# A change to a kernel

A Trainium2 kernel in raw Bass. Each change is traced through the code before it is run; then its result is given, and at the end why.

## The inputs

From the reference program:

~~~python
kernel_name = 'mk_macaron_d1_jaxref_r8_4f3afa'
~~~

The reference program's inputs, by name, type and shape:

~~~text
L0_attn_hidden_states: float32 [4, 256, 512]
L0_attn_Wq: float32 [512, 4096]
L0_attn_Wk: float32 [512, 1024]
L0_attn_Wv: float32 [512, 1024]
L0_attn_Wo: float32 [4096, 512]
L0_ffn_W: float32 [512, 512]
L0_ffn_lora_A: float32 [32, 512]
L0_ffn_lora_B: float32 [512, 32]
L0_ffn_magnitude: float32 [512]
~~~

## The kernel

This version passes the check below. Parts that the changes do not touch are left out, as marked.

~~~python
from contextlib import ExitStack
import concourse.bass as bass
from concourse import mybir
P = 128
B, N, HID = 4, 256, 512
H, KVH, D, W = 32, 8, 128, 64
R = 32
GRP = H // KVH
HEADS = GRP + 1
KT = HID // P
TOK = B * N // P
TT = N // P
NB = N // W
QW = GRP * D
UNITS = KVH * B
EPS = 1e-5
GATE_NORM = 16.0
MOST = 85.0 * GATE_NORM
FAR = -1.0e30
BIG = 3.0e38
F32 = mybir.dt.float32
F32R = mybir.dt.float32r
BF16 = mybir.dt.bfloat16
ALU = mybir.AluOpType
ACT = mybir.ActivationFunctionType
AX_X = mybir.AxisListType.X
KEYS = 5
DQ = KEYS * P
DSTEP = DQ + N
LIN_KEYS = (0, 1, 3, 4)
STATE_KEYS = 2
C_COS, C_SIN, C_WIN, C_LIN, C_ID, C_ONE = 0, TT * D, 2 * TT * D, 2 * TT * D + 3 * P, 2 * TT * D + 5 * P, 2 * TT * D + 6 * P
C_ALL = C_ONE + N
SPLIT_AT = ((0,), (1,), (2, 3), ())
WIN_OF_BLOCK = (0, 1, 2, 1)
def layer_program(nc, hs, wq, wk, wv, wo, fw, la, lb, mag, consts, out):
    ctx = ExitStack()
    with ctx:
        def sb(name, shape, dt=F32):
            return ctx.enter_context(nc.sbuf_tensor(name, shape, dt))
        def sem(name):
            return ctx.enter_context(nc.semaphore(name))
        def sems(name, n=2):
            return [sem(f"{name}{i}") for i in range(n)]
# ... lines 45 to 53 left out
        fwt = sb("fwt", [P, KT, HID])
# ... lines 55 to 66 left out
        G = sb("G", [P, N])
# ... lines 68 to 106 left out
        bank = [ctx.enter_context(nc.psum_tensor(f"bank{i}", [P, 512], F32)) for i in range(8)]
# ... lines 108 to 114 left out
        lb_turned, lb_copied, ba_made, eff_made = sem("lb_turned"), sem("lb_copied"), sem("ba_made"), sem("eff_made")
        squared, rooted, scaled_c, eff_scaled = sem("squared"), sem("rooted"), sem("scaled_c"), sem("eff_scaled")
        fwt_turned, fwt_copied = sem("fwt_turned"), sem("fwt_copied")
        fw_hi_ready, fw_lo_ready = sem("fw_hi_ready"), sem("fw_lo_ready")
# ... lines 119 to 144 left out
        out_made, out_added = sems("out_made"), sems("out_added")
        def over_units(eng, step):
            for b in range(B):
                step(0, b, first=b == 0, last=False)
            with eng.Fori(1, KVH - 1, 2) as g:
                for b in range(B):
                    step(g, b, first=False, last=False, odd=True)
                for b in range(B):
                    step(g + 1, b, first=False, last=False)
            for b in range(B):
                step(KVH - 1, b, first=False, last=b == B - 1, odd=True, last_group=True)
        block = ctx.enter_context(nc.Block())
        @block.sync
        def _(sp):
            sp.dma_start(cst[:, :], consts).then_inc(cst_in, 16)
            sp.dma_start(lb_sb, lb.rearrange("(c p) r -> p c r", p=P)).then_inc(lora_in, 16)
            sp.dma_start(la_sb, la).then_inc(lora_in, 16)
            sp.dma_start(fwt[:, :, :], fw.rearrange("(c p) i -> p c i", p=P)).then_inc(fw_in, 16)
            sp.dma_start(magc[:, :], mag).then_inc(fw_in, 16)
            for i in range(TOK):
                sp.dma_start(x[:, i, :], hs[i * P:(i + 1) * P, :]).then_inc(x_in[i], 16)
            def load_chunk(g, k):
                s = k % 2
                rows = slice(k * P, (k + 1) * P)
                sp.dma_start(w_raw[s][:, 0:QW], wq[rows, bass.ds(g * QW, QW)]).then_inc(w_in[s], 16)
                sp.dma_start(w_raw[s][:, QW:QW + D], wk[rows, bass.ds(g * D, D)]).then_inc(w_in[s], 16)
                sp.dma_start(w_raw[s][:, QW + D:], wv[rows, bass.ds(g * D, D)]).then_inc(w_in[s], 16)
# ... lines 172 to 193 left out
        def _(pe):
            def three(dst, a_hi, a_lo, b_hi, b_lo, start, stop):
                pe.matmul(dst, a_hi, b_hi, start=start, stop=False)
                pe.matmul(dst, a_hi, b_lo, start=False, stop=False)
                return pe.matmul(dst, a_lo, b_hi, start=False, stop=stop)
            def turn_norm(r, i):
                pe.wait_ge(xn_made[r], i + 1)
                if i >= 2:
                    pe.wait_ge(xt_lo_made[r], i - 1)
                for k in range(KT):
                    t = pe.transpose(norm_bank[r][i % 2][:, k * P:(k + 1) * P], xn[r % 2][i % 2][:, k * P:(k + 1) * P],
                                     ident)
                t.then_inc(xn_turned[r], 1)
            def ffn(f):
                i, second = f % TOK, f // TOK
                pe.wait_ge(xt_hi_made[2 * second], i + 1)
                pe.wait_ge(xt_lo_made[2 * second], i + 1)
                if i >= 2:
                    pe.wait_ge(ffn_added, f - 1)
                for k in range(KT):
                    if i == 0:
                        pe.wait_ge(fw_hi_ready, second * KT + k + 1)
                        pe.wait_ge(fw_lo_ready, second * KT + k + 1)
                    cols = slice(i * P, (i + 1) * P)
                    mm = three(score_bank[f % 2][:, :], xt_hi[:, k, cols], xt_lo[:, k, cols],
                               ff_hi[second][:, k, :], ff_lo[second][:, k, :], k == 0, k == KT - 1)
                mm.then_inc(ffn_made, 1)
            pe.wait_ge(cst_in, 16)
            pe.wait_ge(lora_in, 32)
            for c in range(KT):
                t = pe.transpose(bank[0][0:R, c * P:(c + 1) * P], lb_sb[:, c, :], ident)
            t.then_inc(lb_turned, 1)
            pe.wait_ge(lb_copied, 1)
            for c in range(KT):
                pe.matmul(bank[4 + c][:, :], lbT[:, c * P:(c + 1) * P], la_sb, start=True, stop=True).then_inc(ba_made, 1)
            for c in range(KT):
                pe.wait_ge(eff_scaled, c + 1)
                for k in range(KT):
                    t = pe.transpose(bank[k][:, c * P:(c + 1) * P], eff[:, c, k * P:(k + 1) * P], ident)
                t.then_inc(fwt_turned, 1)
            for i in range(TOK + 2):
                if i < TOK:
                    turn_norm(0, i)
                if i == 3:
                    pe.wait_ge(fwt_copied, KT)
                if 0 <= i - 1 < TOK:
                    ffn(i - 1)
                if 0 <= i - 4 < TOK - TT:
                    turn_norm(1, i - 4)
            def project(u, b, tile, wpar, new_weights, first=False):
                if new_weights is not None:
                    pe.wait_ge(w_hi_ready, new_weights)
                    pe.wait_ge(w_lo_ready, new_weights)
                i = b * TT + tile
                cols = slice(i * P, (i + 1) * P)
                if first:
                    pe.wait_ge(xt_hi_made[1], tile + 1)
                    pe.wait_ge(xt_lo_made[1], tile + 1)
                if first and tile == 0:
                    pass
                elif tile == 0:
                    pe.wait_ge(kraw_copied, u)
                else:
                    pe.wait_ge(q_copied[0], u + 1)
                for k in range(KT):
                    mm = three(q_bank[:, :], xt_hi[:, k, cols], xt_lo[:, k, cols],
                               w_hi[wpar][:, k, 0:QW], w_lo[wpar][:, k, 0:QW], k == 0, k == KT - 1)
                mm.then_inc(q_made[tile], 1)
                if tile == 0 and not first:
                    pe.wait_ge(kr_copied, u)
                if tile == 1 and not first:
                    pe.wait_ge(ks_copied, u)
                if tile == 1 and first:
                    pe.wait_ge(kv_copied[0], u + 1)
                for k in range(KT):
                    mm = three(kv_bank[:, 0:2 * D], xt_hi[:, k, cols], xt_lo[:, k, cols],
                               w_hi[wpar][:, k, QW:], w_lo[wpar][:, k, QW:], k == 0, k == KT - 1)
                mm.then_inc(kv_made[tile], 1)
            def output(u, b, wo_count, between=None):
                if b == 0:
                    pe.wait_ge(wo_hi_ready, wo_count)
                    pe.wait_ge(wo_lo_ready, wo_count)
                for tile in range(TT):
                    pe.wait_ge(o_ready[tile], u + 1)
                    for h in range(GRP):
                        pe.matmul(score_bank[tile][:, :], o_r[:, tile, h, :], wo_hi[:, h, :], start=h == 0, stop=False)
                        mm = pe.matmul(score_bank[tile][:, :], o_r[:, tile, h, :], wo_lo[:, h, :], start=False,
                                       stop=h == GRP - 1)
                    mm.then_inc(out_made[tile], 1)
                    if tile == 0 and between:
                        between()
            for tile in range(TT):
                project(0, 0, tile, 0, KT if tile == 0 else None, first=True)
                turn_norm(1, TOK - TT + tile)
            for i in range(TT, TOK):
                pe.wait_ge(xt_hi_made[1], i + 1)
                pe.wait_ge(xt_lo_made[1], i + 1)
            def step(g, b, first, last, odd=False, last_group=False):
                u = g * B + b
                par = int(odd)
                nb, npar = (b + 1, par) if b + 1 < B else (0, 1 - par)
                vu = v[b % 2]
                pe.wait_ge(kv_copied[0], u + 1)
                pe.wait_ge(kv_copied[1], u + 1)
                for tile in range(TT):
                    t = pe.transpose(q_bank[:, tile * P:(tile + 1) * P], qk[tile][:, GRP, :], ident)
# ... lines 300 to 305 left out
                for tile in range(TT):
# ... lines 307 to 310 left out
                    t.then_inc(qr_turned[tile], 1)
                if not last:
                    project(u + 1, nb, 0, npar, (g + 2) * KT if b == B - 1 else None)
                for half in range(2):
                    pe.wait_ge(qr_copied[half], u + 1)
                    if not (isinstance(u, int) and u < 2):
                        pe.wait_ge(out_added[half], u - 1)
                    for n in (2 * half, 2 * half + 1):
                        for hp in range(2):
                            r = (n * 2 + hp) % 4
                            q = qrT[:, n, 2 * hp:2 * hp + 2, :].rearrange("p h t -> p (h t)")
                            if n == 2:
                                pe.matmul(score_bank[1][:, r * P:r * P + W], q, krT[:, 2 * W:3 * W], start=True, stop=True)
                                mm = pe.matmul(score_bank[1][:, r * P + W:(r + 1) * P], q, krT[:, W:2 * W],
                                               start=True, stop=True)
                            else:
                                mm = pe.matmul(score_bank[half][:, r * P:(r + 1) * P], q, krT[:, half * P:(half + 1) * P],
                                               start=True, stop=True)
                    mm.then_inc(scored[half], 1)
                for tile in range(TT):
# ... lines 331 to 333 left out
                    t.then_inc(es_turned[tile], 1)
                if last:
                    pe.wait_ge(kr_copied, u + 1)
                else:
                    pe.wait_ge(kv_copied[0], u + 2)
                for tile in range(TT):
                    t = pe.transpose(kv_bank[:, tile * P:(tile + 1) * P], es[tile][:, GRP, :], ident)
                t.then_inc(ks_turned, 1)
                if not last:
                    project(u + 1, nb, 1, npar, None)
                pe.wait_ge(kg_made, u + 1)
                for half in range(2):
# ... lines 346 to 348 left out
                    for n in (2 * half, 2 * half + 1):
                        for hp in range(2):
                            r = (n * 2 + hp) % 4
                            mm = pe.matmul(lin_bank[half][:, r * P:(r + 1) * P],
                                           qg[:, n, 2 * hp:2 * hp + 2, :].rearrange("p h t -> p (h t)"),
                                           kg[:, LIN_KEYS[n], :], start=True, stop=True)
                    mm.then_inc(lin_made[half], 1)
                pe.transpose(turn_bank[0][:, 0:P], kg[:, STATE_KEYS, :], ident).then_inc(k2_turned, 1)
                def make_state():
                    pe.wait_ge(k2_copied, u + 1)
                    pe.matmul(turn_bank[1][:, 0:D], k2[:, :], vu[:, 0, :], start=True, stop=True).then_inc(state_made, 1)
                pe.wait_ge(masked[0], u + 1)
                pe.wait_ge(masked[1], u + 1)
                if first:
                    make_state()
                else:
                    pb = (b - 1) % B
                    output(u - 1, pb, (g + 1) * GRP if pb == 0 else None, make_state)
                pe.wait_ge(state_copied, u + 1)
                for half in range(2):
# ... lines 369 to 372 left out
                for n, half_cols in ((2, slice(0, 2 * P)), (3, slice(2 * P, 4 * P))):
                    pe.matmul(lin_bank[1][:, half_cols], state[:, n - 2, :],
                              qg[:, n, :, :], start=n == 2, stop=False, skip_group_check=True)
                pe.wait_ge(m_copied[0], u + 1)
                pe.matmul(lin_bank[0][:, :], vu[:, 0, :], mT[:, 0:4, :], start=True, stop=True).then_inc(pv_made[0], 1)
                pe.wait_ge(m_copied[1], u + 1)
                pe.wait_ge(v_mixed, u + 1)
                pe.matmul(lin_bank[1][:, 0:2 * P], vmix[:, :], mT[:, 4:6, :], start=False, stop=False, skip_group_check=True)
                pe.matmul(lin_bank[1][:, 2 * P:4 * P], vu[:, 1, :], mT[:, 6:8, :], start=False, stop=True,
                          skip_group_check=True).then_inc(pv_made[1], 1)
            over_units(pe, step)
            for tile in range(TT):
                pe.wait_ge(m_copied[tile], UNITS)
                turn_norm(2, tile)
            for tile in range(TT):
                pe.wait_ge(out_added[tile], UNITS - 1)
            output(UNITS - 1, B - 1, None)
            for tile in range(TT):
                pe.wait_ge(out_added[tile], UNITS)
            for i in range(TOK):
                if i + TT < TOK:
                    turn_norm(2, i + TT)
                ffn(TOK + i)
        @block.scalar
        def _(act):
            def root(r, i, n=1):
                act.wait_ge(eps_added[r], i + n)
                act.activation(dev[:, i:i + n], meanvar[:, i:i + n, 1], ACT.Sqrt).then_inc(dev_made[r], n)
            def copy_norm(r, i):
                act.wait_ge(xn_turned[r], i + 1)
                if r == 1:
                    act.wait_ge(ffn_made, i + 1)
                act.activation(xt_hi[:, :, i * P:(i + 1) * P],
                               norm_bank[r][i % 2][:, :].rearrange("p (k t) -> p k t", k=KT),
                               ACT.Copy).then_inc(xt_hi_made[r], 1)
            def split_chunk(g, k, par):
                act.wait_ge(w_in[k % 2], (g * 2 + (k // 2 + 1)) * 48)
                act.activation(w_hi[par][:, k, :], w_raw[k % 2][:, :], ACT.Copy).then_inc(w_hi_ready, 1)
            act.wait_ge(lb_turned, 1)
            act.activation(lbT, bank[0][0:R, :], ACT.Copy).then_inc(lb_copied, 1)
            for c in range(KT):
                act.wait_ge(eff_made, c + 1)
                if c >= 2:
                    act.wait_ge(squared, c - 1)
                act.activation(squares[c % 2], eff[:, c, :], ACT.Square, accum_out=norm2[:, c:c + 1]).then_inc(squared, 1)
            act.wait_ge(squared, KT)
            act.activation(colscale[:, :], norm2[:, :], ACT.Sqrt).then_inc(rooted, 1)
            for i in range(0, TOK, TOK // 2):
                root(0, i, TOK // 2)
            for k in range(KT):
                if k < 2:
                    split_chunk(0, k, 0)
            act.wait_ge(fwt_turned, KT)
            for k in range(KT):
                act.activation(ff_hi[0][:, k, :], bank[k][:, :], ACT.Copy).then_inc(fw_hi_ready, 1)
            for i in range(TOK + 2):
                if i < TOK:
                    copy_norm(0, i)
                if i == 1:
                    for k in range(KT):
                        act.wait_ge(fw_lo_ready, k + 1)
                        act.activation(fwt[:, k, :], bank[k][:, :], ACT.Copy).then_inc(fwt_copied, 1)
                if 0 <= i - 2 < TOK:
                    root(1, i - 2)
                if i in (1, 2):
                    split_chunk(0, i + 1, 0)
                if 0 <= i - 4 < TOK - TT:
                    copy_norm(1, i - 4)
            def split_wo(g, h):
                act.wait_ge(wo_in, (g + 1) * 16)
                if not (isinstance(g, int) and g == 0):
                    act.wait_ge(out_made[1], g * B)
                act.activation(wo_hi[:, h, :], wo_raw[:, h, :], ACT.Copy).then_inc(wo_hi_ready, 1)
            def copy_projected(u, upar, tile, first=False):
                act.wait_ge(q_made[tile], u + 1)
                if not first:
                    act.wait_ge(rotated[tile], u)
                    act.wait_ge(es_made[tile], u)
                act.activation(qk[tile][:, 0:GRP, :].rearrange("p h d -> p (h d)"), q_bank[:, :], ACT.Copy)\
                   .then_inc(q_copied[tile], 1)
                act.wait_ge(kv_made[tile], u + 1)
                if not first:
                    act.wait_ge(kraw_turned, u)
                act.activation(qk[tile][:, GRP, :], kv_bank[:, 0:D], ACT.Copy)
                if not (isinstance(u, int) and u < 2):
                    act.wait_ge(pv_made[1], u - 1)
                    act.wait_ge(v_mixed, u - 1)
                act.activation(v[upar][:, tile, :], kv_bank[:, D:2 * D], ACT.Copy).then_inc(kv_copied[tile], 1)
            def exp_projected(u, tile, first=False):
                act.wait_ge(max_made[tile], u + 1)
                act.wait_ge(q_copied[tile], u + 1)
                act.wait_ge(kv_copied[tile], u + 1)
                if not first:
                    act.wait_ge(es_turned[tile], u)
                    act.wait_ge(ks_turned, u)
                    act.wait_ge(es_recip[tile], u)
                for h in range(HEADS):
                    a = act.activation(es[tile][:, h, :], qk[tile][:, h, :], ACT.Exp, bias=nmax[tile][:, h:h + 1],
                                       accum_out=esum[tile][:, h:h + 1])
                a.then_inc(es_made[tile], 1)
            act.preload_act_table_set("natural_log_exp_and_others")
            for tile in range(TT):
                copy_projected(0, 0, tile, first=True)
                copy_norm(1, TOK - TT + tile)
            for tile in range(TT):
                exp_projected(0, tile, first=True)
            def step(g, b, first, last, odd=False, last_group=False):
                u = g * B + b
                par = int(odd)
                act.wait_ge(kraw_turned, u + 1)
                if not first:
                    act.wait_ge(logs_made, u)
                act.activation(krawT[:, :], q_bank[:, 0:N], ACT.Copy).then_inc(kraw_copied, 1)
                act.wait_ge(kr_turned, u + 1)
                if not first:
                    act.wait_ge(scored[1], u)
                act.activation(krT[:, :], kv_bank[:, 0:N], ACT.Copy).then_inc(kr_copied, 1)
                act.wait_ge(abs_made, u + 1)
                act.activation(lnk[:, :], lnk[:, :], ACT.Exp).then_inc(kexp_made, 1)
                for tile in range(TT):
# ... lines 493 to 495 left out
                    act.activation(qrT[:, 2 * tile:2 * tile + 2, :, :].rearrange("p n h t -> p h n t"),
                                   turn_bank[tile][:, :].rearrange("p (h n t) -> p h n t", h=GRP, n=2), ACT.Copy)\
                       .then_inc(qr_copied[tile], 1)
                    if tile == 0:
                        act.wait_ge(kexp_made, u + 1)
                        act.activation(lnk[:, :], lnk[:, :], ACT.Ln, bias=1.0).then_inc(kln_made, 1)
                if b == 1:
                    split_wo(g, 0)
                if not last:
                    copy_projected(u + 1, (b + 1) % 2, 0)
                act.wait_ge(dec_bounded, u + 1)
                act.activation(dec[:, :], dec[:, :], ACT.Exp, scale=1.0 / GATE_NORM).then_inc(gates_made, 1)
# ... lines 508 to 511 left out
                if not first:
                    act.wait_ge(kg_made, u)
                act.activation(ksT[:, :], kv_bank[:, 0:N], ACT.Copy).then_inc(ks_copied, 1)
                if not last:
                    exp_projected(u + 1, 0)
                for half in range(2):
# ... lines 518 to 521 left out
                    a.then_inc(e_made[half], 1)
                if not last:
                    copy_projected(u + 1, (b + 1) % 2, 1)
                act.wait_ge(k2_turned, u + 1)
                if not first:
                    act.wait_ge(state_made, u)
                act.activation(k2[:, :], turn_bank[0][:, 0:D], ACT.Copy).then_inc(k2_copied, 1)
                if not last_group:
                    for k in SPLIT_AT[b]:
                        split_chunk(g + 1, k, 1 - par)
                act.wait_ge(state_made, u + 1)
                act.wait_ge(gates_made, u + 1)
                if not first:
                    act.wait_ge(pv_made[1], u)
                act.activation(state[:, 0, :], turn_bank[1][:, 0:D], ACT.Copy)
                act.activation(state[:, 1, :], turn_bank[1][:, 0:D], ACT.Copy, scale=dec[:, DSTEP:DSTEP + 1])\
                   .then_inc(state_copied, 1)
                for half in range(2):
                    act.wait_ge(m_turned[half], u + 1)
                    if not first:
                        act.wait_ge(pv_made[half], u)
                    act.activation(mT[:, 4 * half:4 * half + 4, :].rearrange("p r q -> p (r q)"), turn_bank[half][:, :],
                                   ACT.Copy).then_inc(m_copied[half], 1)
                if not last:
                    exp_projected(u + 1, 1)
                if last_group:
                    act.activation(ff_hi[1][:, b, :], fwt[:, b, :], ACT.Copy).then_inc(fw_hi_ready, 1)
                for half in range(2):
                    act.wait_ge(pv_made[half], u + 1)
                    if not first:
                        act.wait_ge(o_ready[half], u)
                    act.activation(o_bf[:, half, :, :].rearrange("p h (n t) -> p h n t", n=2),
                                   lin_bank[half][:, :].rearrange("p (n h t) -> p h n t", n=2, h=GRP),
                                   ACT.Copy, scale=0.5).then_inc(o_copied[half], 1)
            over_units(act, step)
            root(2, 0, TOK - TT)
            for i in range(TOK):
                if i == TT:
                    for tile in range(TT):
                        root(2, TOK - TT + tile)
                copy_norm(2, i)
        @block.vector
        def _(dve):
            def statistics(r, i):
                if r == 0:
                    dve.wait_ge(x_in[i], 16)
                elif r == 1:
                    dve.wait_ge(ffn_added, i + 1)
                elif i >= TOK - TT:
                    dve.wait_ge(out_added[i % TT], UNITS)
                dve.bn_stats(stat[:, i, :], x[:, i, :]).then_inc(stats_made[r], 1)
                dve.wait_ge(stats_made[r], i + 1)
                if r >= 1:
                    dve.wait_ge(xn_made[r - 1], i + 1)
                dve.bn_aggr(meanvar[:, i, :], stat[:, i, :]).then_inc(aggregated[r], 1)
                dve.wait_ge(aggregated[r], i + 1)
                dve.tensor_scalar(meanvar[:, i, 1:2], meanvar[:, i, 1:2], EPS, None, ALU.add).then_inc(eps_added[r], 1)
            def invert_dev(r, i, n=1):
                dve.wait_ge(dev_made[r], i + n)
                dve.reciprocal(rstd[:, i:i + n], dev[:, i:i + n]).then_inc(rstd_made[r], n)
            def normalise(r, i):
                dve.wait_ge(rstd_made[r], i + 1)
                if i >= 2:
                    dve.wait_ge(xn_turned[r], i - 1)
                dve.tensor_scalar(xn[r % 2][i % 2], x[:, i, :], meanvar[:, i, 0:1], rstd[:, i:i + 1],
                                  ALU.subtract, ALU.mult).then_inc(xn_made[r], 1)
            def rest_norm(r, i):
                cols = slice(i * P, (i + 1) * P)
                dve.wait_ge(xt_hi_made[r], i + 1)
                dve.tensor_tensor(xt_lo[:, :, cols], norm_bank[r][i % 2][:, :].rearrange("p (k t) -> p k t", k=KT),
                                  xt_hi[:, :, cols].bitcast(F32), ALU.subtract).then_inc(xt_lo_made[r], 1)
            def add_ffn(f):
                dve.wait_ge(ffn_made, f + 1)
                dve.tensor_tensor(x[:, f % TOK, :], score_bank[f % 2][:, :], x[:, f % TOK, :], ALU.add)\
                   .then_inc(ffn_added, 1)
            for i in range(TOK // 2):
                statistics(0, i)
            dve.wait_ge(fw_in, 32)
            for c in range(KT):
                dve.wait_ge(ba_made, c + 1)
                dve.tensor_tensor(eff[:, c, :], bank[4 + c][:, :], fwt[:, c, :], ALU.add).then_inc(eff_made, 1)
            for i in range(TOK // 2, TOK - 1):
                statistics(0, i)
            dve.wait_ge(rooted, 1)
            dve.reciprocal(norm2[:, :], colscale[:, :]).then_inc(scaled_c, 1)
            dve.wait_ge(scaled_c, 1)
            dve.scalar_tensor_tensor(out=colscale[:, :], in0=norm2[:, :], scalar=0.5, in1=magc[:, :],
                                     op0=ALU.mult, op1=ALU.mult).then_inc(scaled_c, 1)
            dve.wait_ge(scaled_c, 2)
            for c in range(KT):
                dve.tensor_scalar(eff[:, c, :], eff[:, c, :], colscale[:, c:c + 1], None, ALU.mult).then_inc(eff_scaled, 1)
            invert_dev(0, 0, TOK // 2)
            normalise(0, 0)
            normalise(0, 1)
            statistics(0, TOK - 1)
            for k in range(KT):
                dve.wait_ge(fw_hi_ready, k + 1)
                dve.tensor_tensor(ff_lo[0][:, k, :], bank[k][:, :], ff_hi[0][:, k, :].bitcast(F32), ALU.subtract)\
                   .then_inc(fw_lo_ready, 1)
            for i in range(TOK + 2):
                if i < TOK:
                    rest_norm(0, i)
                if i == 1:
                    invert_dev(0, TOK // 2, TOK // 2)
                if 0 <= i - 2 < TOK:
                    add_ffn(i - 2)
                    statistics(1, i - 2)
                    invert_dev(1, i - 2)
                    normalise(1, i - 2)
                if 0 <= i - 4 < TOK - TT:
                    rest_norm(1, i - 4)
            def prepare(u, tile, first=False):
                dve.wait_ge(q_copied[tile], u + 1)
                dve.wait_ge(kv_copied[tile], u + 1)
                if not first:
                    dve.wait_ge(es_made[tile], u)
                dve.tensor_reduce(nmax[tile][:, :], qk[tile][:, :, :], AX_X, ALU.max, negate=True)\
                   .then_inc(max_made[tile], 1)
                if not first:
                    dve.wait_ge(roped[tile], u)
                    dve.wait_ge(kr_turned, u)
                    dve.wait_ge(qr_turned[tile], u)
                dve.tensor_tensor(rc[tile][:, :, :], qk[tile][:, :, :],
                                  cos[:, tile, :].unsqueeze(1).to_broadcast([P, HEADS, D]), ALU.mult)
                for a, b in ((0, D // 2), (D // 2, 0)):
                    r = dve.tensor_tensor(rs[tile][:, :, a:a + D // 2], qk[tile][:, :, b:b + D // 2],
                                          sin[:, tile, a:a + D // 2].unsqueeze(1).to_broadcast([P, HEADS, D // 2]),
                                          ALU.mult)
                r.then_inc(rotated[tile], 1)
            def invert(u, tile, first=False):
                dve.wait_ge(es_made[tile], u + 1)
                if not first:
                    dve.wait_ge(es_scaled[tile], u)
                dve.reciprocal(erec[tile][:, :], esum[tile][:, :]).then_inc(es_recip[tile], 1)
            def add_output(u, b):
                for tile in range(TT):
                    i = b * TT + tile
                    dve.wait_ge(out_made[tile], u + 1)
                    dve.tensor_tensor(x[:, i, :], score_bank[tile][:, :], x[:, i, :], ALU.add).then_inc(out_added[tile], 1)
            for tile in range(TT):
                prepare(0, tile, first=True)
                rest_norm(1, TOK - TT + tile)
            for tile in range(TT):
                invert(0, tile, first=True)
            def step(g, b, first, last, odd=False, last_group=False):
                u = g * B + b
                dve.wait_ge(kraw_copied, u + 1)
                dve.scalar_tensor_tensor(out=lnk[:, :], in0=krawT[:, :], scalar=-1.0, in1=krawT[:, :],
                                         op0=ALU.mult, op1=ALU.min).then_inc(abs_made, 1)
                dve.wait_ge(kv_copied[0], u + 1)
                dve.wait_ge(kv_copied[1], u + 1)
                if not first:
                    dve.wait_ge(pv_made[1], u)
                dve.tensor_copy(vmix[0:W, :], v[b % 2][0:W, 1, :])
# ... lines 676 to 695 left out
                dve.wait_ge(dec_made, u + 1)
                dve.tensor_scalar(dec[:, :], dec[:, :], MOST, None, ALU.min).then_inc(dec_bounded, 1)
                if not last:
                    prepare(u + 1, 0)
                for half in range(2):
                    dve.wait_ge(scored[half], u + 1)
                    dve.nop(nofuse=True)
                    for r in range(4 * half, 4 * half + 4):
                        m = dve.tensor_tensor_reduce(sc[:, r, :], score_bank[half][:, (r % 4) * P:(r % 4 + 1) * P],
# ... lines 705 to 724 left out
                dve.tensor_tensor(kg[:, 3:5, :], ksT[:, P:2 * P].unsqueeze(1).to_broadcast([P, 2, P]),
                                  dec[:, 3 * P:5 * P].rearrange("p (n s) -> p n s", n=2), ALU.mult).then_inc(kg_made, 1)
                if not last:
                    invert(u + 1, 0)
                for half in range(2):
# ... lines 730 to 736 left out
                                      lin_bank[half][:, :].rearrange("p (n h k) -> p n h k", n=2, h=2),
                                      lin.unsqueeze(2).to_broadcast([P, 2, 2, P]), ALU.min).then_inc(lin_masked[half], 1)
                    dve.wait_ge(e_recip[half], u + 1)
                    dve.wait_ge(lin_masked[half], u + 1)
                    for r in range(4 * half, 4 * half + 4):
                        m = dve.scalar_tensor_tensor(out=mix[:, r, :], in0=sc[:, r, :], scalar=srec[:, r:r + 1],
                                                     in1=mix[:, r, :], op0=ALU.mult, op1=ALU.add)
                    m.then_inc(mixed[half], 1)
                if not last:
                    prepare(u + 1, 1)
                if not first:
                    add_output(u - 1, (b - 1) % B)
                if not last:
                    invert(u + 1, 1)
            over_units(dve, step)
            for i in range(TOK - TT):
                statistics(2, i)
            invert_dev(2, 0, TOK - TT)
            for tile in range(TT):
                normalise(2, tile)
            for tile in range(TT):
                rest_norm(2, tile)
            add_output(UNITS - 1, B - 1)
            for tile in range(TT):
                normalise(2, TT + tile)
            for tile in range(TT):
                statistics(2, TOK - TT + tile)
            for i in range(TT, TOK + 1):
                if i < TOK:
                    rest_norm(2, i)
                if i == TT:
                    for tile in range(TT):
                        invert_dev(2, TOK - TT + tile)
                if i + TT < TOK:
                    normalise(2, i + TT)
                add_ffn(TOK + i - TT)
            add_ffn(2 * TOK - 1)
        @block.gpsimd
        def _(pool):
            def split_chunk(g, k, par):
                pool.wait_ge(w_hi_ready, g * KT + (k + 1))
                pool.tensor_tensor(w_lo[par][:, k, :], w_raw[k % 2][:, :], w_hi[par][:, k, :].bitcast(F32), ALU.subtract)\
                    .then_inc(w_lo_ready, 1)
            def split_wo(g, h):
                pool.wait_ge(wo_hi_ready, g * GRP + (h + 1))
                pool.tensor_tensor(wo_lo[:, h, :], wo_raw[:, h, :], wo_hi[:, h, :].bitcast(F32), ALU.subtract)\
                    .then_inc(wo_lo_ready, 1)
            def rope(u, tile):
                pool.wait_ge(rotated[tile], u + 1)
                pool.tensor_tensor(rc[tile][:, :, :], rc[tile][:, :, :], rs[tile][:, :, :], ALU.add)\
                    .then_inc(roped[tile], 1)
            def scale(u, tile):
                pool.wait_ge(es_recip[tile], u + 1)
                pool.tensor_tensor(es[tile][:, :, :], es[tile][:, :, :],
                                   erec[tile][:, :].unsqueeze(2).to_broadcast([P, HEADS, D]), ALU.mult)\
                    .then_inc(es_scaled[tile], 1)
            split_chunk(0, 0, 0)
            split_chunk(0, 1, 0)
            for i in range(2, TOK):
                pool.wait_ge(rstd_made[0], TOK // 2 if i < TOK // 2 else TOK)
                pool.wait_ge(xn_made[0], i)
                pool.wait_ge(xn_turned[0], i - 1)
                pool.tensor_scalar(xn[0][i % 2], x[:, i, :], meanvar[:, i, 0:1], rstd[:, i:i + 1],
                                   ALU.subtract, ALU.mult).then_inc(xn_made[0], 1)
                if i in (4, 5):
                    split_chunk(0, i - 2, 0)
            for tile in range(TT):
                rope(0, tile)
                scale(0, tile)
            def step(g, b, first, last, odd=False, last_group=False):
                u = g * B + b
                par = int(odd)
                if b == 1:
                    split_wo(g, 0)
                if not last:
                    rope(u + 1, 0)
                if b == 1:
                    split_wo(g, 1)
                    split_wo(g, 2)
                if not last:
                    scale(u + 1, 0)
                if b == 1:
                    split_wo(g, 3)
                if not last_group:
                    for k in SPLIT_AT[b]:
                        split_chunk(g + 1, k, 1 - par)
                if not last:
                    rope(u + 1, 1)
                    scale(u + 1, 1)
                for half in range(2):
                    pool.wait_ge(o_copied[half], u + 1)
                    if not first:
                        pool.wait_ge(out_made[half], u)
                    pool.nop(nofuse=True)
                    pool.tensor_copy(o_r[:, half, :, :], o_bf[:, half, :, :]).then_inc(o_ready[half], 1)
                if last_group:
                    pool.wait_ge(fw_hi_ready, KT + b + 1)
                    pool.tensor_tensor(ff_lo[1][:, b, :], fwt[:, b, :], ff_hi[1][:, b, :].bitcast(F32), ALU.subtract)\
                        .then_inc(fw_lo_ready, 1)
            over_units(pool, step)
def shape_constants():
# ... lines 838 to 859 left out
def kernel(L0_attn_hidden_states, L0_attn_Wq, L0_attn_Wk, L0_attn_Wv, L0_attn_Wo, L0_ffn_W, L0_ffn_lora_A,
# ... lines 861 to 873 left out
    args = [nc.dram_tensor(name, a.shape, mybir.dt.from_np(a.dtype), kind="ExternalInput").ap()
            for name, a in arrays.items()]
    args.append(nc.dram_tensor("out_dram", (B * N, HID), F32, kind="ExternalOutput").ap())
# ... lines 877 to 880 left out
~~~

## The check

Each version is built for the chip and then run in the instruction-level simulator with its race detector on. The run must end, and the outputs must be finite and agree with the reference within bounds. A version can fail by a data race, a semaphore race, a deadlock, NaN or inf, wrong values, a read of memory that it has not written, or a refusal by the build. The simulator fills memory that was never written with NaN and refuses most reads of bytes that still belong to an earlier tile.

## Change 1, to the kernel above

~~~diff
--- before.py
+++ after.py
@@ -226,20 +226,14 @@
             pe.wait_ge(lb_copied, 1)
             for c in range(KT):
                 pe.matmul(bank[4 + c][:, :], lbT[:, c * P:(c + 1) * P], la_sb, start=True, stop=True).then_inc(ba_made, 1)
+            pe.wait_ge(eff_made, KT)
+            turn_norm(0, 0)
+            turn_norm(0, 1)
             for c in range(KT):
                 pe.wait_ge(eff_scaled, c + 1)
                 for k in range(KT):
                     t = pe.transpose(bank[k][:, c * P:(c + 1) * P], eff[:, c, k * P:(k + 1) * P], ident)
                 t.then_inc(fwt_turned, 1)
-            for i in range(TOK + 2):
-                if i < TOK:
-                    turn_norm(0, i)
-                if i == 3:
-                    pe.wait_ge(fwt_copied, KT)
-                if 0 <= i - 1 < TOK:
-                    ffn(i - 1)
-                if 0 <= i - 4 < TOK - TT:
-                    turn_norm(1, i - 4)
             def project(u, b, tile, wpar, new_weights, first=False):
                 if new_weights is not None:
                     pe.wait_ge(w_hi_ready, new_weights)
@@ -249,7 +243,7 @@
                 if first:
                     pe.wait_ge(xt_hi_made[1], tile + 1)
                     pe.wait_ge(xt_lo_made[1], tile + 1)
-                if first and tile == 0:
+                if tile == 0 and first:
                     pass
                 elif tile == 0:
                     pe.wait_ge(kraw_copied, u)
@@ -282,9 +276,21 @@
                     mm.then_inc(out_made[tile], 1)
                     if tile == 0 and between:
                         between()
-            for tile in range(TT):
-                project(0, 0, tile, 0, KT if tile == 0 else None, first=True)
-                turn_norm(1, TOK - TT + tile)
+            for i in range(2, TOK):
+                ffn(i - 2)
+                turn_norm(0, i)
+                if i == 3:
+                    pe.wait_ge(fwt_copied, KT)
+                if i >= 4:
+                    turn_norm(1, i - 4)
+            ffn(TOK - 2)
+            turn_norm(1, TOK - 4)
+            project(0, 0, 0, 0, KT, first=True)
+            ffn(TOK - 1)
+            turn_norm(1, TOK - 3)
+            project(0, 0, 1, 0, None, first=True)
+            for i in range(TOK - TT, TOK):
+                turn_norm(1, i)
             for i in range(TT, TOK):
                 pe.wait_ge(xt_hi_made[1], i + 1)
                 pe.wait_ge(xt_lo_made[1], i + 1)
@@ -410,6 +416,7 @@
                 act.activation(w_hi[par][:, k, :], w_raw[k % 2][:, :], ACT.Copy).then_inc(w_hi_ready, 1)
             act.wait_ge(lb_turned, 1)
             act.activation(lbT, bank[0][0:R, :], ACT.Copy).then_inc(lb_copied, 1)
+            root(0, 0, TOK // 2)
             for c in range(KT):
                 act.wait_ge(eff_made, c + 1)
                 if c >= 2:
@@ -417,27 +424,26 @@
                 act.activation(squares[c % 2], eff[:, c, :], ACT.Square, accum_out=norm2[:, c:c + 1]).then_inc(squared, 1)
             act.wait_ge(squared, KT)
             act.activation(colscale[:, :], norm2[:, :], ACT.Sqrt).then_inc(rooted, 1)
-            for i in range(0, TOK, TOK // 2):
-                root(0, i, TOK // 2)
-            for k in range(KT):
-                if k < 2:
-                    split_chunk(0, k, 0)
+            copy_norm(0, 0)
+            copy_norm(0, 1)
+            root(0, TOK // 2, TOK // 2)
+            split_chunk(0, 0, 0)
+            split_chunk(0, 1, 0)
             act.wait_ge(fwt_turned, KT)
             for k in range(KT):
                 act.activation(ff_hi[0][:, k, :], bank[k][:, :], ACT.Copy).then_inc(fw_hi_ready, 1)
-            for i in range(TOK + 2):
-                if i < TOK:
-                    copy_norm(0, i)
-                if i == 1:
-                    for k in range(KT):
-                        act.wait_ge(fw_lo_ready, k + 1)
-                        act.activation(fwt[:, k, :], bank[k][:, :], ACT.Copy).then_inc(fwt_copied, 1)
-                if 0 <= i - 2 < TOK:
-                    root(1, i - 2)
-                if i in (1, 2):
-                    split_chunk(0, i + 1, 0)
-                if 0 <= i - 4 < TOK - TT:
+            for k in range(KT):
+                act.wait_ge(fw_lo_ready, k + 1)
+                act.activation(fwt[:, k, :], bank[k][:, :], ACT.Copy).then_inc(fwt_copied, 1)
+            for i in range(2, TOK):
+                copy_norm(0, i)
+                root(1, i - 2)
+                if i in (2, 3):
+                    split_chunk(0, i, 0)
+                if i >= 4:
                     copy_norm(1, i - 4)
+            root(1, TOK - 2)
+            copy_norm(1, TOK - 4)
             def split_wo(g, h):
                 act.wait_ge(wo_in, (g + 1) * 16)
                 if not (isinstance(g, int) and g == 0):
@@ -470,10 +476,13 @@
                     a = act.activation(es[tile][:, h, :], qk[tile][:, h, :], ACT.Exp, bias=nmax[tile][:, h:h + 1],
                                        accum_out=esum[tile][:, h:h + 1])
                 a.then_inc(es_made[tile], 1)
+            copy_projected(0, 0, 0, first=True)
+            root(1, TOK - 1)
+            copy_norm(1, TOK - 3)
             act.preload_act_table_set("natural_log_exp_and_others")
-            for tile in range(TT):
-                copy_projected(0, 0, tile, first=True)
-                copy_norm(1, TOK - TT + tile)
+            copy_projected(0, 0, 1, first=True)
+            for i in range(TOK - TT, TOK):
+                copy_norm(1, i)
             for tile in range(TT):
                 exp_projected(0, tile, first=True)
             def step(g, b, first, last, odd=False, last_group=False):
@@ -544,6 +553,8 @@
                                    ACT.Copy).then_inc(m_copied[half], 1)
                 if not last:
                     exp_projected(u + 1, 1)
+                if last:
+                    root(2, 0, TOK - TT)
                 if last_group:
                     act.activation(ff_hi[1][:, b, :], fwt[:, b, :], ACT.Copy).then_inc(fw_hi_ready, 1)
                 for half in range(2):
@@ -554,7 +565,6 @@
                                    lin_bank[half][:, :].rearrange("p (n h t) -> p h n t", n=2, h=GRP),
                                    ACT.Copy, scale=0.5).then_inc(o_copied[half], 1)
             over_units(act, step)
-            root(2, 0, TOK - TT)
             for i in range(TOK):
                 if i == TT:
                     for tile in range(TT):
@@ -600,8 +610,10 @@
             for c in range(KT):
                 dve.wait_ge(ba_made, c + 1)
                 dve.tensor_tensor(eff[:, c, :], bank[4 + c][:, :], fwt[:, c, :], ALU.add).then_inc(eff_made, 1)
-            for i in range(TOK // 2, TOK - 1):
-                statistics(0, i)
+            invert_dev(0, 0, TOK // 2)
+            normalise(0, 0)
+            normalise(0, 1)
+            statistics(0, TOK // 2)
             dve.wait_ge(rooted, 1)
             dve.reciprocal(norm2[:, :], colscale[:, :]).then_inc(scaled_c, 1)
             dve.wait_ge(scaled_c, 1)
@@ -610,26 +622,27 @@
             dve.wait_ge(scaled_c, 2)
             for c in range(KT):
                 dve.tensor_scalar(eff[:, c, :], eff[:, c, :], colscale[:, c:c + 1], None, ALU.mult).then_inc(eff_scaled, 1)
-            invert_dev(0, 0, TOK // 2)
-            normalise(0, 0)
-            normalise(0, 1)
-            statistics(0, TOK - 1)
+            for i in range(TOK // 2 + 1, TOK):
+                statistics(0, i)
+            rest_norm(0, 0)
             for k in range(KT):
                 dve.wait_ge(fw_hi_ready, k + 1)
                 dve.tensor_tensor(ff_lo[0][:, k, :], bank[k][:, :], ff_hi[0][:, k, :].bitcast(F32), ALU.subtract)\
                    .then_inc(fw_lo_ready, 1)
-            for i in range(TOK + 2):
-                if i < TOK:
-                    rest_norm(0, i)
-                if i == 1:
-                    invert_dev(0, TOK // 2, TOK // 2)
-                if 0 <= i - 2 < TOK:
-                    add_ffn(i - 2)
-                    statistics(1, i - 2)
-                    invert_dev(1, i - 2)
-                    normalise(1, i - 2)
-                if 0 <= i - 4 < TOK - TT:
+            rest_norm(0, 1)
+            invert_dev(0, TOK // 2, TOK // 2)
+            def after_ffn(i):
+                add_ffn(i)
+                statistics(1, i)
+                invert_dev(1, i)
+                normalise(1, i)
+            for i in range(2, TOK):
+                rest_norm(0, i)
+                after_ffn(i - 2)
+                if i >= 4:
                     rest_norm(1, i - 4)
+            after_ffn(TOK - 2)
+            rest_norm(1, TOK - 4)
             def prepare(u, tile, first=False):
                 dve.wait_ge(q_copied[tile], u + 1)
                 dve.wait_ge(kv_copied[tile], u + 1)
@@ -658,9 +671,12 @@
                     i = b * TT + tile
                     dve.wait_ge(out_made[tile], u + 1)
                     dve.tensor_tensor(x[:, i, :], score_bank[tile][:, :], x[:, i, :], ALU.add).then_inc(out_added[tile], 1)
-            for tile in range(TT):
-                prepare(0, tile, first=True)
-                rest_norm(1, TOK - TT + tile)
+            prepare(0, 0, first=True)
+            after_ffn(TOK - 1)
+            rest_norm(1, TOK - 3)
+            prepare(0, 1, first=True)
+            for i in range(TOK - TT, TOK):
+                rest_norm(1, i)
             for tile in range(TT):
                 invert(0, tile, first=True)
             def step(g, b, first, last, odd=False, last_group=False):
@@ -746,19 +762,20 @@
                     prepare(u + 1, 1)
                 if not first:
                     add_output(u - 1, (b - 1) % B)
+                if last_group and b >= 1:
+                    for tile in range(TT):
+                        statistics(2, (b - 1) * TT + tile)
+                if last:
+                    invert_dev(2, 0, TOK - TT)
+                    for tile in range(TT):
+                        normalise(2, tile)
                 if not last:
                     invert(u + 1, 1)
             over_units(dve, step)
-            for i in range(TOK - TT):
-                statistics(2, i)
-            invert_dev(2, 0, TOK - TT)
-            for tile in range(TT):
-                normalise(2, tile)
             for tile in range(TT):
                 rest_norm(2, tile)
+                normalise(2, TT + tile)
             add_output(UNITS - 1, B - 1)
-            for tile in range(TT):
-                normalise(2, TT + tile)
             for tile in range(TT):
                 statistics(2, TOK - TT + tile)
             for i in range(TT, TOK + 1):
~~~

### Trace

1. Hunks in order.
- PE prologue: adds `pe.wait_ge(eff_made, KT)`, `turn_norm(0, 0)` and `turn_norm(0, 1)` before the `fwt_turned` transposes; the old loop goes.
- `project`: the condition is reordered only.
- PE: new loop i=2..7, then ffn(6), turn_norm(1,4), project tile 0, ffn(7), turn_norm(1,5), project tile 1, turn_norm(1,6) and (1,7).
- ACT prologue: `root(0,0,4)` before the squares, copy_norm(0,0/1) before `fwt_turned`, fwt copies grouped; tail split around `copy_projected`.
- ACT step: `root(2, 0, TOK - TT)` moves into the last step.
- DVE prologue: invert_dev, normalise(0,0/1) before `rooted`; `after_ffn` helper; prepare(0,0) before after_ffn(7).
- DVE step: `statistics(2, ...)` for b>=1 of the last group, then invert_dev and normalise in the last step; the epilogue is rearranged. Touches x, stat, meanvar, rstd, xn[0].

2. Opening, deadlock question. DVE does statistics(0,0..3), so `eps_added[0]`=4. ACT copies lbT, then `root(0,0,4)` waits for 4 and gives `dev_made[0]`=4. DVE adds eff four times (`eff_made`=4), inverts, and normalises 0 and 1 (`xn_made[0]`=2). PE has `eff_made`=4, so turn_norm(0,0/1) run. ACT's squares need only `eff_made`; `rooted` precedes copy_norm, so DVE's `wait_ge(rooted, 1)` passes. `root(0,4,4)` needs `eps_added[0]`=8: DVE gives it through statistics(0,4), then 5..7 after eff_scaled, none of which waits on ACT beyond `rooted`. No cycle.

3. Banks in the opening. Bank assignments are left out. The old PE code issued turn_norm(0,0) and ffn(0) while ACT's fwt copies could still read bank[0..3], so norm_bank[0] and score_bank lie in bank[4..7]. DVE reads bank[4+c] up to `eff_made`=4, and `pe.wait_ge(eff_made, KT)` closes that reuse. Transposes into bank[0..3] follow `lb_copied`. Whether `squares`, `eff`, `xn` and `xt_hi` share SBUF bytes is in left-out lines; not guessed.

4. Middle loop, i=4. PE: ffn(2) needs `xt_lo_made[0]`>=3 (DVE rest_norm(0,2), at i=2) and `ffn_added`>=1 (after_ffn(0)). turn_norm(0,4) needs `xn_made[0]`>=5 from pool, which needs `rstd_made[0]`>=8, given by invert_dev(0,4,4) after rest_norm(0,1). turn_norm(1,0) needs `xn_made[1]`>=1, given at DVE i=2. DVE's normalise(1,2) needs `xn_turned[1]`>=1, which is that turn_norm(1,0). ACT copy_norm(1,0) needs `ffn_made`>=1. At i=3, `pe.wait_ge(fwt_copied, KT)` needs ACT's four copies, which follow `fw_lo_ready` 1..4; DVE issues those after rest_norm(0,0) only. Closed.

5. Last trips. i=7: ffn(5), turn_norm(0,7), turn_norm(1,3) with `xn_made[1]`>=4 from DVE i=5. ffn(6) needs `ffn_added`>=5 from DVE i=6. turn_norm(1,4) needs `xn_made[1]`>=5, also i=6. DVE after_ffn(6) ends with `xn_turned[1]`>=5, met. project tile 0 needs 4 and 4 of the w counts; the splits of chunks 2 and 3 are at ACT i=2,3 and pool i=4,5. ffn(7) needs `ffn_added`>=6 from DVE i=7. project tile 1 waits `q_copied[0]`>=1, which ACT gives before root(1,7). DVE prepare(0,0), then after_ffn(7) with `xn_turned[1]`>=6 from turn_norm(1,5). Then copy_norm(1,6/7) and rest_norm(1,6/7) match turn_norm(1,6/7). Counts end at 8. No deadlock.

6. Could project tile 0 overwrite a bank that rest_norm(0,7) still reads, as ffn(7)'s wait now comes after it? That needs q_bank or kv_bank to be one of norm_bank[0]'s banks. The assignment lines are left out, so this stays unresolved and carries little weight.

7. Last step. ACT root(2,0,6) waits `eps_added[2]`>=6. DVE's statistics cover b=1: i=0,1; b=2: i=2,3; b=3: i=4,5, total 6. Before them DVE waits for `out_made`=31 (unit 30 output), which PE issues before waiting on `state_copied`. DVE then waits `dev_made[2]`=6, and ACT reaches root after both m_copied. Its m_turned needs `mixed`, already done by DVE. PE's turn_norm(2,0/1) need `m_copied[tile]`=32 and xn_made[2]. No cycle.

8. Who orders the new read of x? In group 7, b=1, u=29: `add_output(u - 1, (b - 1) % B)` performs
`dve.tensor_tensor(x[:, i, :], score_bank[tile][:, :], x[:, i, :], ALU.add).then_inc(out_added[tile], 1)` for i=0, then i=1. The next DVE instruction is statistics(2,0): `dve.bn_stats(stat[:, i, :], x[:, i, :])`, reading x[:,0,:]. Inside `statistics`, r=2 waits only under `elif i >= TOK - TT`, that is i>=6; for i=0 there is no wait. Between the write of x[0] and its read there is only `wait_ge(out_made[1], 29)`, a PE count, and the add into x[1].

9. Does that PE count imply the first add has ended? PE's waits on it are `pe.wait_ge(out_added[half], u - 1)`: at u=29 that demands 28, while the add in question makes 29. PE produces out_made[1]=29 in the same output call without waiting for 29. So it does not order them.

10. Does DVE queue order serve? The Trainium skill, on VectorE's DRAIN, says that the drain does not make a same-engine read-after-write safe and a semaphore is what orders it, although a single intervening op did remove the stale reads it measured. So values may well come out right, but the ordering is not established. The kernel itself treats own-engine RAW this way elsewhere: `dve.wait_ge(ffn_added, i + 1)` at r==1 right after add_ffn, `dve.wait_ge(out_added[i % TT], UNITS)` after add_output, `act.wait_ge(kexp_made, u + 1)` with a copy between.

11. Was it ordered before? Old statistics(2,0..5) ran after the loop. x[4] was written in the last step, but bn_stats of x[0] was followed by `dve.wait_ge(stats_made[r], i + 1)`, a wait on a later DVE op, before x[4] was read. Now b=2 reads x[2] and b=3 reads x[4] straight after the adds too. The odd tiles (1, 3, 5) are covered by the even tile's stats_made wait; the even ones are not.

12. Epilogue: normalise(2,2) needs `xn_turned[2]`>=1, met; add_output(31) then statistics(2,6/7) wait `out_added`=32. Operands are unchanged in kind, so legality is not in question.

13. Weighing: no deadlock in the printed lines; banks and aliases are partly hidden. The fault found is the unordered write and read of x[:,0,:] (then x[2], x[4]) on VectorE in the last group, present on every schedule. With a race detector on, a data race is expected, with values otherwise probably right.

Verdict before the run: it fails with a data race (chance of passing: 14 in 100).

### Result

The version failed with a data race.

~~~text
RaceCondition: Single-core race (core 0)
READ(x) without proper synchronization with prior op WRITE(x) which is DVE instruction #1732, but this READ is only synchronized with DVE instructions through #1723.
Prior Instruction I-6425 : DVE TensorTensor wait:S[out_made0]>=29 out=[dt.float32@x_set:[[4096, 128], [1, 512]]] in=[dt.float32@bank4_set:[[512, 128], [1, 512]], dt.float32@x_set:[[4096, 128], [1, 512]]] op=AluOpType.add  update:S[out_added0]++1
Current Instruction I-6428 : DVE BNStats out=[dt.float32@stat_set:[[48, 128], [1, 6]]] in=[dt.float32@x_set:[[4096, 128], [1, 512]]]  update:S[stats_made2]++1
~~~

## Trying a fix

Step 8 found this: I-6425, waiting `out_made0>=29`, is DVE #1732; the BNStats I-6428 is synchronized only through #1723. Tile i must wait for its own add, `out_added[i % TT]` at `UNITS - B + i // TT + 1`: 29, 30, 31, then the existing 32.

~~~diff
--- before.py
+++ after.py
@@ -578,6 +578,6 @@
                 elif r == 1:
                     dve.wait_ge(ffn_added, i + 1)
-                elif i >= TOK - TT:
-                    dve.wait_ge(out_added[i % TT], UNITS)
+                else:
+                    dve.wait_ge(out_added[i % TT], UNITS - B + i // TT + 1)
                 dve.bn_stats(stat[:, i, :], x[:, i, :]).then_inc(stats_made[r], 1)
                 dve.wait_ge(stats_made[r], i + 1)
~~~

Each add to x in the last group is now awaited before its `bn_stats`, for odd tiles too. The counts are reached by adds that VectorE has already issued, so no cycle arises; tiles 6 and 7 keep 32. The later `normalise` calls follow these waits. What remains is a fault hidden after I-6428, in the last step, the epilogue or a left-out bank assignment; the printed waits there look complete. Chance of passing: 88 in 100.

The patched version passed the check.

The run confirms that the one edit closes the race and that nothing behind it fails in the last step or the epilogue; the patched version was not run on a chip. It cures the fault and keeps every move of the change. "Tile i must wait for its own add" is too strong for odd tiles: the even tile's `stats_made` wait already orders them. The added wait on odd tiles is harmless, and the hunks were not tested singly.

## Why change 1 failed

The rule is that a write and a later read of the same bytes on VectorE need a wait or an explicit drain between them; it comes from the message and from the Trainium skill on VectorE's DRAIN. The wait may be on the count of the write or on that of a later compute instruction of the same queue. Before the change, tiles 0 to 3 had been added in earlier steps, so that VectorE's own `lin_masked` waits of a later step stood between, and the `stats_made` wait after tile 0 preceded tile 4's read. That page also measured that one intervening op removes the stale read, and the odd tile's add stands between, so harm on a chip is unclear.

The trace in hindsight. Step 8 decided it, naming the pair that the message prints. Step 9 rightly ruled out PE's `out_added` waits, and step 10 rightly left the values open. Steps 3 and 6 touched left-out lines on bank and buffer assignment. The patched version differs from the failing one only in the wait inside `statistics`, so its pass shows that the simulator found no deadlock in the reordered prologue and no norm-bank conflict of the kind that step 6 left open.

To carry over. When a read is moved closer behind its writer on the same VectorE queue, check that a wait between them, on the write's count or on that of a later compute instruction of the queue, still covers the new indices and counts, since a condition such as `i >= TOK - TT` may have fitted only the old placement.
